# A change to a kernel

A Trainium2 kernel in Tile. Each change is traced through the code before it is run; then its result is given, and at the end why.

## The kernel

This version passes the check below. Parts that the changes do not touch are left out, as marked.

~~~python
from contextlib import ExitStack
from functools import partial
from itertools import chain
import concourse.bass as bass
import concourse.tile as tile
from concourse import mybir
from concourse._compat import with_exitstack
from concourse.hw_specs import get_activation_tables
from concourse.masks import make_identity
F32 = mybir.dt.float32
F32R = mybir.dt.float32r
AF = mybir.ActivationFunctionType
ALU = mybir.AluOpType
AX = mybir.AxisListType
PSUM = bass.MemoryType.PSUM
DRAM = bass.MemoryType.DRAM
@with_exitstack
def conv_preact_kernel(
    ctx: ExitStack,
    tc: tile.TileContext,
    x: bass.AP,
    conv_wt: bass.AP,
# ... lines 23 to 29 left out
):
    nc = tc.nc
    B, C, H, W = x.shape
    G = 8
    GC = C // G
    P = 128
    NH = H // P
    K = 5
    KK = K * K
    NL = C * KK
    PAD = K // 2
    HP = H + 2 * PAD
    NS = 8
    EPS = 1e-5
    SW = 32
    NST = W // SW
    SP = SW + 2 * PAD
    CI = 8
    CX = 128
    JG = 4
    LAG = 1
    RP = P + 2
    CT = (W + 2) * RP
    QC = 4
    QW = W // (P // QC)
    QG = 4
    RT = 2
    NT = P // (RT * C)
    RD = RT + 2
    RU = 16
    SA = 3
    XA = 5
    NU = H // RU
    LAG1 = 2
    const = ctx.enter_context(tc.tile_pool(name="const", bufs=1))
    dram = ctx.enter_context(tc.tile_pool(name="dram", bufs=1, space=DRAM))
    hs = [dram.tile([NST, HP, C, SP], F32, name=f"hs{b}") for b in range(B)]
    hst = [[dram.tile([C, CT], F32, name=f"hst{b}_{h}") for h in range(NH)] for b in range(B)]
    hsl = [[dram.tile([C, 2, CT], F32, name=f"hsl{b}_{h}") for h in range(NH)] for b in range(B)]
    CP = H * W + 1024
    x1s = [dram.tile([C, CP], F32, name=f"x1s{b}") for b in range(B)]
    sls = [dram.tile([C, CP], F32, name=f"sls{b}") for b in range(B)]
    ones = const.tile([P, P], F32, name="ones")
    nc.vector.memset(ones, 1.0 / P)
    mhalf = const.tile([P, G], F32, name="mhalf")
    nc.vector.memset(mhalf, -0.5)
    ub = const.tile([P, 1], F32, name="ub")
    ubrow = const.tile([1, C, NS], F32, name="ubrow")
    for s in range(NS):
        nc.vector.memset(ubrow[:, :, s : s + 1], 3.5 - s)
    ident = const.tile([P, P], F32, name="ident")
    make_identity(nc, ident)
    sel = const.tile([C, C, NS], F32, name="sel")
    nc.vector.tensor_copy(sel, ident[0:C, 0:C].unsqueeze(2).to_broadcast([C, C, NS]))
    onec = const.tile([P, 1], F32, name="onec")
    nc.vector.memset(onec, 1.0)
    flag = const.tile([1, 1], mybir.dt.int32, name="flag")
    gsel_sb = const.tile([P, G], F32, name="gsel_sb")
    nc.sync.dma_start(gsel_sb, gsel)
    bias_sb = const.tile([P, 1], F32, name="bias_sb")
    nc.sync.dma_start(bias_sb[0 : 6 * C], bias_w)
    nc.sync.dma_start(bias_sb[6 * C : P], bias_w[0 : P - 6 * C])
    wm = const.tile([P, K, C, K], F32, name="wm")
    KT = 6 * C + 1
    wn = const.tile([KT, K, C, K], F32R, name="wn")
    wt = const.tile([P, RD, 3, RT, C], F32, name="wt")
    nc.gpsimd.memset(wt, 0.0)
    ws = const.tile([RD * C, 3, RT, C], F32, name="ws")
    nc.gpsimd.memset(ws, 0.0)
    zrow = const.tile([C, W], F32, name="zrow")
    nc.gpsimd.memset(zrow, 0.0)
    edge = const.tile([P, 5], F32, name="edge")
    stat1 = ctx.enter_context(tc.tile_pool(name="stat1", bufs=1))
    st1 = [const.tile([P, G, NH * (W // CX), 6], F32, name=f"st1_{b}") for b in range(B)]
    def group_stats(pool, psum, st, name):
        mv = pool.tile([P, G, 2], F32, name=f"mv_{name}", tag="mv")
        for g in range(G):
            nc.vector.bn_aggr(mv[:, g, :], st[:, g].rearrange("p n s -> p (n s)"))
        mps = psum.tile([P, G], F32, name=f"mps_{name}", tag="qp")
        nc.tensor.matmul(mps, lhsT=ones, rhs=mv[:, :, 0], start=True, stop=True)
        mean = pool.tile([P, G], F32, name=f"mean_{name}", tag="mean")
        nc.vector.tensor_copy(mean, mps)
        d = pool.tile([P, G], F32, name=f"d_{name}", tag="d")
        nc.vector.tensor_sub(d, mv[:, :, 0], mean)
        nc.vector.tensor_mul(d, d, d)
        nc.vector.tensor_add(d, d, mv[:, :, 1])
        vps = psum.tile([P, G], F32, name=f"vps_{name}", tag="qp")
        nc.tensor.matmul(vps, lhsT=ones, rhs=d, start=True, stop=True)
        var = pool.tile([P, G], F32, name=f"var_{name}", tag="var")
        nc.vector.tensor_scalar(var, vps, EPS, None, ALU.add)
        rstd = pool.tile([P, G], F32, name=f"rstd_{name}", tag="rstd")
        nc.gpsimd.tensor_tensor(rstd, var, mhalf, ALU.pow)
        return mean, rstd
    def spline(f, t, r1, s2, s1):
        nc.scalar.activation(r1, t, AF.Relu, bias=1.0, scale=-1.0)
        nc.scalar.activation(s2, t, AF.Square, bias=2.0, scale=-1.0)
        nc.scalar.activation(s1, r1, AF.Square, scale=2.0)
        nc.vector.tensor_scalar(t, t, 2.0, 2.0, ALU.min, ALU.subtract)
        nc.vector.tensor_mul(s2, s2, t)
        nc.vector.tensor_mul(s1, s1, r1)
        nc.vector.tensor_add(f, s2, s1)
    def scales(b, psum):
        def small(n, name):
            return stat1.tile([P, n], F32, name=f"{name}_{b}", tag=name)
        mv = stat1.tile([P, G, 2], F32, name=f"mv_{b}", tag="mv")
        for g in range(G):
            nc.vector.bn_aggr(mv[:, g, :], st1[b][:, g].rearrange("p n s -> p (n s)"))
        yield
        ps = psum()[:, 0:G]
        nc.tensor.matmul(ps, lhsT=ones, rhs=mv[:, :, 0], start=True, stop=True)
        yield
        mean, d, rstd = small(G, "mean"), small(G, "d"), small(G, "rstd")
        q = stat1.tile([P, 6], F32, name=f"q_{b}", tag=f"q{b}")
        nc.vector.tensor_sub(d, mv[:, :, 0], ps)
        nc.vector.tensor_mul(mean, gsel_sb, ps)
        nc.vector.reduce_sum(q[:, 1:2], mean, AX.X)
        yield
        nc.scalar.activation(d, d, AF.Square)
        yield
        ps = psum()[:, 0:G]
        nc.tensor.matmul(ps, lhsT=ones, rhs=d, start=True, stop=False)
        nc.tensor.matmul(ps, lhsT=ones, rhs=mv[:, :, 1], start=False, stop=True)
        yield
        nc.vector.tensor_scalar(rstd, ps, EPS, None, ALU.add)
        yield
        nc.gpsimd.tensor_tensor(rstd, rstd, mhalf, ALU.pow)
        nc.gpsimd.tensor_mul(rstd, rstd, gsel_sb)
        yield
        nc.vector.reduce_sum(q[:, 0:1], rstd, AX.X)
        nc.vector.tensor_scalar(q[:, 1:2], q[:, 1:2], q[:, 0:1], -1.0, ALU.mult, ALU.mult)
        for k in range(2):
            nc.vector.tensor_scalar(q[:, 2 + k : 3 + k], q[:, k : k + 1], 2.5, None, ALU.mult)
        yield
        ps = psum()[:, 0:2]
        nc.tensor.matmul(
            ps, lhsT=sel.rearrange("p c s -> p (c s)"), rhs=q[0:C, 2:4], start=True, stop=True
        )
        yield
        nc.vector.tensor_copy(q[:, 4:5], ps[:, 0:1])
        nc.vector.tensor_add(q[:, 5:6], ps[:, 1:2], ub)
        sc[b] = tuple(q[:, k : k + 1] for k in (0, 1, 4, 5))
        yield
    sc = {}
    nrm = [const.tile([P, 2, G], F32, name=f"nrm{b}") for b in range(B)]
    NIM = 3
    def norm_tiles(prep):
        xps = [prep.tile([P, QC, W + 2 * PAD], F32, name=f"xp{h}", bufs=1) for h in range(NH)]
        tts, his, los = [
            [prep.tile([P, NH, QG, RP], d, name=f"{v}{n}", bufs=1) for n in range(2)]
            for v, d in (("tt", F32), ("hi", F32R), ("lo", F32R))
        ]
        for t in (*tts, *xps):
            nc.gpsimd.memset(t, 0.0)
        for t in (*his, *los):
            nc.gpsimd.memset(t.bitcast(F32), 0.0)
        return prep, xps, tts, his, los
    zero = const.tile([PAD * C, max(RP, NST * SP)], F32, name="zero")
    nc.vector.memset(zero, 0.0)
    zpad = const.tile([P, QC, PAD], F32, name="zpad")
    nc.vector.memset(zpad, 0.0)
    def normalize(b, ptr, tiles, held=None, copier=None):
        prep, xps, tts, his, los = tiles
        copier = copier or nc.scalar.copy
        for e in (0, HP - PAD):
            for r in range(PAD):
                nc.sync.dma_start(
                    hs[b][:, e + r].rearrange("s c w -> c s w"),
                    zero[0:C, 0 : NST * SP].rearrange("c (s w) -> c s w", s=NST),
                )
        for h in range(NH):
            for w in (0, (W + 1) * RP):
                nc.sync.dma_start(hst[b][h][:, w : w + RP], zero[0:C, 0:RP])
                nc.sync.dma_start(
                    hsl[b][h][:, :, w : w + RP].rearrange("c t r -> (c t) r"), zero[:, 0:RP]
                )
        moves = []
        def move():
            for f in [f for i, f in moves if i <= 0]:
                f()
            moves[:] = [(i - 1, f) for i, f in moves if i > 0]
        def load(q, h):
            if held is None and q < C // QC:
                nc.sync.dma_start(
                    xps[h][:, :, PAD : PAD + W],
                    x[b, q * QC : (q + 1) * QC, h * P : (h + 1) * P, :].rearrange(
                        "c p w -> p c w"),
                )
        def put_rows(q, h, hsp):
            r0 = PAD + h * P
            nc.sync.dma_start(
                hs[b][:, r0 : r0 + P, q * QC : (q + 1) * QC, :].rearrange(
                    "s r c w -> r s (c w)"),
                hsp.rearrange("p s c w -> p s (c w)"),
            )
        def put_columns(q, n):
            g0 = n * QG
            for h in range(NH):
                for to, ti, t in ((hst, 0, tts[n]), (hsl, 0, his[n]), (hsl, 1, los[n])):
                    d = to[b][h]
                    m = 2 if to is hsl else 1
                    t = t if t.dtype == F32 else t.bitcast(F32)
                    nc.sync.dma_start(
                        bass.AP(
                            tensor=d.tensor,
                            offset=d.offset + q * QC * m * CT + ti * CT + (1 + g0) * RP,
                            ap=[[QW * RP, W // QW], [m * CT, QC], [1, QG * RP]],
                        ),
                        t[:, h].rearrange("p g r -> p (g r)"),
                    )
        def border(t):
            nc.scalar.copy(t[:, 1, :, 0:1], t[:, 0, :, P : P + 1])
            nc.scalar.copy(t[:, 0, :, RP - 1 :], t[:, 1, :, 1:2])
        hts = {}
        def rows(q):
            for h in range(NH):
                xp = xps[h] if held is None else held[h][:, q * QC : (q + 1) * QC]
                hsp = prep.tile([P, NST, QC, SP], F32, name=f"hsp{b}_{q}_{h}", tag="hsp")
                ht = prep.tile([P, QW, W // QW, QC], F32, name=f"ht{b}_{q}_{h}", tag=f"ht{h}")
                hts[q, h] = ht
                for k in range(QC // GC):
                    g = q * (QC // GC) + k
                    kc = slice(k * GC, (k + 1) * GC)
                    how = dict(scale=nrm[b][:, 0, g : g + 1], bias=nrm[b][:, 1, g : g + 1])
                    nc.scalar.activation(
                        hsp[:, :, kc, :].rearrange("p s c w -> p c s w"),
                        bass.AP(
                            tensor=xp.tensor, offset=xp.offset + k * GC * (W + 2 * PAD),
                            ap=[xp.ap[0], [W + 2 * PAD, GC], [SW, NST], [1, SP]],
                        ),
                        AF.Identity, **how,
                    )
                    if k == QC // GC - 1:
                        nc.scalar.copy(hsp[:, 0, :, 0:PAD], zpad)
                        nc.scalar.copy(hsp[:, NST - 1, :, PAD + SW :], zpad)
                        moves.append((4, partial(put_rows, q, h, hsp)))
                    yield
                    nc.scalar.activation(
                        ht[:, :, :, kc].rearrange("p g w c -> p c w g"),
                        xp[:, kc, PAD : PAD + W].rearrange("p c (w g) -> p c w g", g=QW),
                        AF.Identity, **how,
                    )
                    if k == QC // GC - 1:
                        moves.append((4, partial(load, q + 1, h)))
                    yield
        def columns(q, n, h):
            tp = ptr.tile([P, QG, P], F32, name=f"tp{b}_{q}_{n}_{h}", tag="tp")
            def copy(t, to):
                to(t[:, h, :, 1 : 1 + P], tp)
                if h == 0:
                    to(t[:, 1, :, 0:1], tp[:, :, P - 1 :])
                else:
                    to(t[:, 0, :, RP - 1 :], tp[:, :, 0:1])
            for k in range(QG):
                nc.tensor.transpose(
                    tp[:, k, :], hts[q, h][:, n * QG + k].rearrange("p w c -> p (w c)"), ident
                )
            yield
# ... lines 287 to 289 left out
            nc.vector.tensor_sub(
                los[n][:, h, :, 1 : 1 + P], tp, his[n][:, h, :, 1 : 1 + P].bitcast(F32)
            )
            if h == NH - 1:
                moves.append((5, partial(border, los[n])))
                moves.append((9, partial(put_columns, q, n)))
            yield
            yield
# ... lines 298 to 302 left out
        for _ in rows(0):
# ... lines 304 to 320 left out
    with tc.tile_pool(name="prep0", bufs=2) as prep, tc.tile_pool(
        name="pre", bufs=1
    ) as pre, tc.tile_pool(
        name="xin", bufs=3
    ) as xin, tc.tile_pool(name="stat", bufs=2) as stat, tc.tile_pool(
        name="pstat", bufs=1, space=PSUM
    ) as pstat, tc.tile_pool(name="ptr0", bufs=3, space=PSUM) as ptr0:
        tiles = norm_tiles(prep)
        held = [pre.tile([P, C, W + 2 * PAD], F32, name=f"held{h}") for h in range(NH)]
        def load_x(n):
            b, h = divmod(n, NH)
            if b == 0:
                t = held[h][:, :, PAD : PAD + W]
                nc.gpsimd.memset(held[h][:, :, 0:PAD], 0.0)
                nc.gpsimd.memset(held[h][:, :, PAD + W :], 0.0)
            else:
                t = xin.tile([P, C, W], F32, name=f"xin_{n}", tag="xin")
            nc.sync.dma_start(t, x[b, :, h * P : (h + 1) * P, :].rearrange("c p w -> p c w"))
            return t
        loaded = [load_x(n) for n in range(5)]
        wr = pre.tile([P, NL], F32, name="wr")
# ... lines 342 to 346 left out
        wnr = pre.tile([KT, NL], F32, name="wnr")
# ... lines 348 to 357 left out
        sw = pre.tile([P, 3, 9, nm], F32, name="sw")
        ss = pre.tile([P, 3, 9, nm], F32, name="ss")
# ... lines 360 to 368 left out
        bw = pre.tile([nm, 9, nm], F32, name="bw")
        nc.sync.dma_start(bw, base_w)
        ups = pstat.tile([P, 1], F32, name="ups", tag="hps")
# ... lines 372 to 377 left out
        wps = pstat.tile([1, NL], F32, name="wps", tag="wps")
        def prepare0():
            def places(t):
                return t.rearrange("p (c m d) -> p m c d", c=C, m=K)
            wp = pre.tile([KT, K, C, K], F32, name="wp")
# ... lines 383 to 385 left out
            whi = pre.tile([KT, K, C, K], F32R, name="whi")
# ... lines 387 to 390 left out
            aw = pre.tile([P, 2, NL], F32, name="aw")
            nc.scalar.activation(aw[:, 0], wr, AF.Square)
            nc.scalar.activation(aw[0:KT, 1], wnr, AF.Square)
            times = pre.tile([KT, 1], F32, name="times")
# ... lines 395 to 399 left out
        def prepare1():
            nc.gpsimd.tensor_mul(sw, sw, ss)
            wc = pre.tile([P, 3, nm], F32, name="wc")
# ... lines 403 to 407 left out
            wb1 = pre.tile([nm, nm], F32, name="wb1")
# ... lines 409 to 416 left out
        hm = pre.tile([P, B * NH], F32, name="hm")
        xq = pre.tile([P, C, W], F32R, name="xq")
        idr = pre.tile([P, P], F32R, name="idr")
        nc.scalar.copy(idr, ident)
        ahead = iter(())
        for b in range(B):
            st = stat.tile([P, G, NH * (GC if b == 0 else 1), 6], F32, name=f"st0_{b}", tag=f"st0{min(b, 1)}")
            for hf in range(NH):
# ... lines 425 to 438 left out
                sq = pstat.tile([P, W], F32, name=f"sq_{n}", tag="sq")
# ... lines 440 to 450 left out
            ms = stat.tile([P, 2], F32, name=f"ms_{b}", tag="ms")
# ... lines 452 to 463 left out
            if b == 0:
                ahead = normalize(0, ptr0, tiles, held, nc.vector.tensor_copy)
                next(ahead)
        for _ in ahead:
            pass
        hm1 = pre.tile([P, 1], F32, name="hm1")
        nc.vector.tensor_reduce(hm1, hm, AX.X, ALU.max)
        hps = pstat.tile([1, P], F32, name="hps", tag="hps")
        nc.tensor.matmul(hps, lhsT=hm1, rhs=ident, start=True, stop=True)
        bd = pre.tile([1, 3], F32, name="bd")
        nc.vector.tensor_reduce(bd[:, 0:1], hps, AX.X, ALU.max)
        nc.vector.tensor_scalar(bd[:, 0:1], bd[:, 0:1], 9.0, 1.0, ALU.mult, ALU.add)
        nc.vector.tensor_reduce(bd[:, 1:2], wps, AX.X, ALU.max)
        nc.vector.tensor_mul(bd[:, 2:3], bd[:, 0:1], bd[:, 1:2])
        nc.vector.tensor_scalar(bd[:, 2:3], bd[:, 2:3], 40.0 * 40.0, None, ALU.is_lt)
        nc.vector.tensor_copy(flag, bd[:, 2:3])
    def in_order(first, last):
        for i in nc.cur_bb.bb.instructions[first:]:
            if isinstance(i, (mybir.BassTileRelease, mybir.BassTilePoolBoundary)):
                continue
            if i.engine in last:
                behind(i, last[i.engine])
            last[i.engine] = i.name
        return last
    def behind(i, name):
        tc.add_manual_dep(
            i, name,
            mybir.DependencyInfo(
                mybir.DependencyClass.NoSync, mybir.DependencyReason.DATA
            ),
            reason="order",
        )
    def newest(engine):
        return [i for i in nc.cur_bb.bb.instructions if i.engine == engine][-1]
    SPE, ACTE = mybir.EngineType.SP, mybir.EngineType.Activation
    def layer0(shift):
        arm = "g" if shift else ""
        marks = {}
        first = len(nc.cur_bb.bb.instructions)
        with tc.tile_pool(name=f"prep{arm}", bufs=2) as prep, tc.tile_pool(
            name=f"im{arm}", bufs=NIM
        ) as imp, tc.tile_pool(name=f"l0{arm}", bufs=2) as l0, tc.tile_pool(
            name=f"nd{arm}", bufs=3
        ) as ndp, tc.tile_pool(name=f"x1{arm}", bufs=3) as x1p, tc.tile_pool(name=f"ptr{arm}", bufs=1, space=PSUM) as ptr, tc.tile_pool(
            name=f"plog{arm}", bufs=3, space=PSUM
        ) as plog, tc.tile_pool(name=f"prc{arm}", bufs=1, space=PSUM) as prc:
            ans = [imp.tile([KT, CI * RP], F32R, name=f"an{n}{arm}", bufs=1) for n in range(NIM)]
# ... lines 511 to 516 left out
            strips = [(b, hf, s) for b in range(B) for hf in range(NH) for s in range(NST)]
            nci = SW // CI
            def load_im(n):
                b, hf, s = strips[n // nci]
                j0 = s * SW + n % nci * CI
                run = CI * RP - 2
                am = imp.tile([P, CI * RP], F32, name=f"am{n}{arm}", tag="am")
                d = hst[b][hf]
                for dj in range(3):
                    nd = 3 if dj < 2 else 2
                    nc.sync.dma_start(
                        am[dj * 3 * C : dj * 3 * C + nd * C, 0:run],
                        bass.AP(
# ... lines 530 to 535 left out
                for r in (0, 2 * C):
                    nc.sync.dma_start(
                        an.bitcast(F32)[r : r + 2 * C, 0:run],
                        bass.AP(
# ... lines 540 to 542 left out
                    )
                return am, an
            def load_u(n):
                b, hf, s = strips[n]
                u = l0.tile([P, K, C, SP], F32, name=f"u_{n}{arm}", tag="u")
                for m in range(K):
                    r0 = hf * P + m
                    nc.sync.dma_start(u[:, m], hs[b][s, r0 : r0 + P])
                return u
            def load_xc(n):
                b, hf, s = strips[n]
                xc = x1p.tile([P, C, CX], F32, name=f"xc_{n}{arm}", tag="xc")
                nc.sync.dma_start(
                    xc, x[b, :, hf * P : (hf + 1) * P, s * SW : s * SW + CX].rearrange(
                        "c p w -> p c w")
                )
                return xc
            waiting, later = [], []
            def after(k, f, *args):
                later.append([k, partial(f, *args)])
            def step():
                due = [f for k, f in later if k == 0]
                later[:] = [[k - 1, f] for k, f in later if k > 0]
                for f in due:
                    f()
            def sums():
                nd, j, e, done = waiting.pop(0)
                nc.vector.tensor_reduce(
                    nd[:, :, j : j + JG, :], e.rearrange("p t j m c d -> p t j c m d"),
                    AX.XY, ALU.add,
                )
                if done is not None:
                    done()
            def finish(n, nd, xc):
                after(LAG + 2, seed, n, nd, xc)
            def seed(n, nd, xc):
                r = prc.tile([P, SW, C], F32, name=f"r_{n}{arm}", tag="r")
                nc.scalar.activation(r, nd[:, 0], AF.Ln)
                nc.scalar.activation(r, r, AF.Exp, scale=-1.0)
                after(1, divide, n, nd, xc, r)
            def divide(n, nd, xc, r):
                nc.vector.tensor_mul(nd[:, 0], nd[:, 0], r)
                nc.vector.scalar_tensor_tensor(r, nd[:, 0], 2.0, r, ALU.subtract, ALU.mult)
                nc.vector.tensor_mul(nd[:, 1], nd[:, 1], r)
                after(LAG + 3, apply, n, nd, xc)
            def apply(n, nd, xc):
                w0 = strips[n][2] * SW % CX
                v = xc[:, :, w0 : w0 + SW]
                nc.gpsimd.tensor_sub(v, v, nd[:, 1].rearrange("p j c -> p c j"))
                if w0 + SW == CX:
                    after(2, statistics, n, xc)
            def statistics(n, xc):
                b, hf, s = strips[n]
                k = hf * (W // CX) + s * SW // CX
                for g in range(G):
                    nc.vector.bn_stats(
                        st1[b][:, g, k, :],
                        xc[:, g * GC : (g + 1) * GC, :].rearrange("p c w -> p (c w)"),
                    )
                after(2, store, n, xc)
            def store(n, xc):
                b, hf, s = strips[n]
                c0 = s * SW + SW - CX
                v = x1s[b][:, 0 : H * W].rearrange("c (p w) -> p c w", w=W)
                nc.scalar.dma_start(v[hf * P : (hf + 1) * P, :, c0 : c0 + CX], xc)
            nc.scalar.add_instruction(
# ... lines 609 to 616 left out
            us = [load_u(0)]
            ims.append(load_im(1))
            nxc, xc = load_xc(0), None
            ahead = iter(())
            for n, (b, hf, s) in enumerate(strips):
                if (hf, s) == (0, 0):
                    for _ in ahead:
                        pass
                    ahead = normalize(b + 1, ptr, tiles) if b + 1 < B else iter(())
                    if b == B - 1:
                        first_scales = scales(0, lambda: ptr.tile(
                            [P, QG, P], F32, name=f"ps0{arm}", tag="tp"
                        )[:, 0])
                last = (hf, s) == (NH - 1, NST - 1)
                if last:
                    for _ in ahead:
                        pass
                u = us.pop(0)
                if s * SW % CX == 0:
                    xc = nxc
                nd = ndp.tile([P, 2, SW, C], F32, name=f"nd_{n}{arm}", tag="nd")
                for j in range(0, SW, JG):
                    if j % CI == 0:
                        k = n * nci + j // CI
                        if k + 2 < len(strips) * nci:
                            ims.append(load_im(k + 2))
                        am, an = ims.pop(0)
                    if j == SW // 2:
                        if n + 1 < len(strips):
                            us.append(load_u(n + 1))
                        if s * SW % CX == 2 * SW and n + 2 < len(strips):
                            nxc = load_xc(n + 2)
                    e = l0.tile([P, 2, JG, K, C, K], F32, name=f"e_{n}_{j}{arm}", tag="e", bufs=LAG + 3)
                    for j1 in range(0, JG, 2):
                        lg = plog.tile([P, 2, 512], F32, name=f"lg_{n}_{j}_{j1}{arm}", tag="lg")
# ... lines 652 to 662 left out
                        if shift:
                            mx = l0.tile([P, 2, C], F32, name=f"mx_{n}_{j}_{j1}{arm}", tag="mx")
# ... lines 665 to 674 left out
                            nc.scalar.activation(ev, ev, AF.Exp)
                        else:
                            nc.scalar.activation(ev, lg[:, :, :NL], AF.Exp)
                    uv = bass.AP(
                        tensor=u.tensor, offset=u.offset + j,
                        ap=[u.ap[0], [1, JG], [SP, K * C], [1, K]],
                    )
                    nc.gpsimd.tensor_tensor(
                        e[:, 1].rearrange("p j m c d -> p j (m c) d"),
                        e[:, 0].rearrange("p j m c d -> p j (m c) d"), uv, ALU.mult,
                    )
                    done = partial(finish, n, nd, xc) if j + JG == SW else None
                    waiting.append((nd, j, e, done))
                    if len(waiting) > LAG:
                        sums()
                    step()
                    next(ahead, None)
                    if b == B - 1 and j == 0 and s > 0:
                        next(first_scales, None)
                if n == 0:
                    for t in sls:
                        for r in (0, H + 1):
                            nc.sync.dma_start(t[:, r * W : (r + 1) * W], zrow)
                if n == len(strips) - NST // 2:
                    marks[SPE] = newest(SPE).name
                if n == len(strips) - 2:
                    marks[ACTE] = newest(ACTE).name
            while waiting:
                sums()
            while later:
                step()
            return in_order(first, {}), marks
    def layer1(arm, last, marks):
        first = len(nc.cur_bb.bb.instructions)
        with ExitStack() as pools:
            def pool(name, bufs=1, **kw):
                return pools.enter_context(tc.tile_pool(name=f"{name}{arm}", bufs=bufs, **kw))
            def temps(name):
                p = pool(name)
                return [p.tile([P, RU // 2 + 1, W], F32, name=f"{name}{k}{arm}") for k in range(3)]
            def fixed(name, shape, n=1):
                p = pool(name)
                t = [p.tile(shape, F32, name=f"{name}{k}{arm}") for k in range(n)]
                return t
            XT, FT = [P, RU + 1, W], [P, RU + 2, W + 2]
            xt0, tmp0, xsp = fixed("xta", XT), temps("ta"), pool("xs", XA)
            f0, xrp = fixed("fa", FT), pool("xr", LAG1 + 2)
            tmp1, xt1, f1 = temps("tb"), fixed("xtb", XT), fixed("fb", FT)
            sl = fixed("sl", [RD * C, RU // RT, W + 2], 2)
            xtt, fb = xt0 + xt1 + fixed("xtc", XT), f0 + f1 + fixed("fc", FT)
            pad = fixed("pad", [P, W + 2])[0]
            pstat = pool("pstat1", space=PSUM)
            py = pool("py", 4, space=PSUM)
            units = [(b, u) for b in range(B) for u in range(NU)]
            def rows(t, dims, r):
                return bass.AP(tensor=t.tensor, offset=t.offset + r * W, ap=dims)
            def span(u):
                return 1 if u == 0 else 2, RU + 1 if u == NU - 1 else RU + 2
            def load_x(n):
                b, u = units[n]
                lo, hi = span(u)
                nc.sync.dma_start(
                    xtt[n % 3][:, 0 : hi - lo, :],
                    rows(x1s[b], [[CP, C], [0, NS], [1, (hi - lo) * W]], u * RU - 1 + lo),
                )
            def load_rows(n, p, name):
                b, u = units[n]
                t = p.tile([P, 2, W], F32, name=f"{name}_{n}{arm}", tag=name)
                for g in range(2):
                    nc.sync.dma_start(t[:, g], rows(x1s[b], [[W, 8], [CP, C], [1, W]], u * RU + 8 * g))
                return t
            def silu(n, t):
                b, u = units[n]
                nc.scalar.activation(t, t, AF.Silu, scale=sc[b][0], bias=sc[b][1])
            def put_silu(n, t):
                b, u = units[n]
                for g in range(2):
                    nc.sync.dma_start(
                        rows(sls[b], [[W, 8], [CP, C], [1, W]], 1 + u * RU + 8 * g), t[:, g]
                    )
            def load_silu(n):
                b, u = units[n]
                for d in range(RD):
                    nc.sync.dma_start(
                        sl[n % 2][d * C : (d + 1) * C, :, 1 : W + 1],
                        rows(sls[b], [[CP, C], [RT * W, RU // RT], [1, W]], u * RU + d),
                    )
            def features(n):
                b, u = units[n]
                lo, hi = span(u)
                mid = (lo + hi + 1) // 2
                for (a, z), tmp in (((lo, mid), tmp0), ((mid, hi), tmp1)):
                    xt = xtt[n % 3][:, a - lo : z - lo]
                    nc.scalar.activation(xt, xt, AF.Abs, scale=sc[b][2], bias=sc[b][3])
                    spline(fb[n % 3][:, a:z, 1 : W + 1], xt, *(t[:, 0 : z - a, :] for t in tmp))
            def halo(n):
                b, u = units[n]
                f = fb[n % 3]
                if u == 0:
                    nc.gpsimd.tensor_copy(f[:, 0, :], pad)
                else:
                    nc.sync.dma_start(f[:, 0:2, :], fb[(n - 1) % 3][:, RU : RU + 2, :])
                if u == NU - 1:
                    nc.gpsimd.tensor_copy(f[:, RU + 1, :], pad)
            waiting = []
            def put():
                b, u, yp, xr = waiting.pop(0)
                nc.vector.scalar_tensor_tensor(xr, yp, bias_sb, xr, ALU.add, ALU.add)
                for g in range(2):
                    nc.sync.dma_start(
                        rows(out[b], [[W, 8], [H * W, C], [1, W]], u * RU + 8 * g), xr[:, g]
                    )
            def outputs(n, xr):
                b, u = units[n]
                yp = py.tile([P, 2, W], F32, name=f"yp_{n}{arm}", tag="yp")
                M = RT * C
                for k, (d, e) in enumerate((d, e) for d in range(RD) for e in range(3)):
                    for t in range(NT):
                        nc.tensor.matmul(
                            yp[t * M : (t + 1) * M],
                            lhsT=wt[:, d, e].rearrange("p r o -> p (r o)"),
                            rhs=fb[n % 3][:, t * RT + d : t * RT + d + 9 : 8, e : e + W],
                            start=k == 0, stop=False,
                        )
                for e in range(3):
                    for t in range(NT):
                        nc.tensor.matmul(
                            yp[t * M : (t + 1) * M],
                            lhsT=ws[:, e].rearrange("p r o -> p (r o)"),
                            rhs=sl[n % 2][:, t : t + NT + 1 : NT, e : e + W],
                            start=False, stop=e == 2,
                        )
                waiting.append((b, u, yp, xr))
            more = chain(*(
                scales(b, lambda: pstat.tile([P, 8], F32, name=f"ps{arm}", tag="ps"))
                for b in range(1, B)
            ))
            load_x(0)
            ss = [load_rows(n, xsp, "xs") for n in range(XA)]
            load_x(1)
            nc.gpsimd.tensor_copy(pad, edge[:, 4:5].to_broadcast([P, W + 2]))
            for t in fb:
                for e in (0, W + 1):
                    nc.gpsimd.tensor_copy(
                        t[:, :, e : e + 1],
                        edge[:, 4:5].unsqueeze(2).to_broadcast([P, RU + 2, 1]),
                    )
            for t in sl:
                for e in (0, W + 1):
                    nc.gpsimd.memset(t[:, :, e : e + 1], 0.0)
            features(0)
            first_silu = len(nc.cur_bb.bb.instructions)
            for n in range(SA):
                t = ss.pop(0)
                silu(n, t)
                put_silu(n, t)
            load_silu(0)
            made = []
            for n in range(len(units)):
                if n > 0:
                    next(more, None)
                    features(n)
                if n + 2 < len(units):
                    load_x(n + 2)
                halo(n)
                for m, t in made:
                    put_silu(m, t)
                made = []
                if n + SA < len(units):
                    t = ss.pop(0)
                    silu(n + SA, t)
                    made.append((n + SA, t))
                if n + XA < len(units):
                    ss.append(load_rows(n + XA, xsp, "xs"))
                xr = load_rows(n, xrp, "xr")
                if len(waiting) >= LAG1:
                    put()
                if n + 1 < len(units):
                    load_silu(n + 1)
                outputs(n, xr)
            while waiting:
                put()
            order = {e: i for e, i in last.items() if e not in marks}
            in_order(first, order | marks)
            behind(
                next(i for i in nc.cur_bb.bb.instructions[first_silu:] if i.engine == ACTE),
                last[ACTE],
            )
# ... lines 863 to 870 left out
def kernel(x, L0_conv_conv_w, L0_conv_conv_b, L1_conv_base_weight, L1_conv_spline_weight,
# ... lines 872 to 875 left out
    C = 16
    def taps(w):
        w = np.asarray(w)
        w = w.reshape(C, C, 9, 3, 3, -1).transpose(3, 1, 2, 5, 4, 0)
        return w.reshape(3 * C, 9, -1, 3 * C)
    cw = np.asarray(L0_conv_conv_w)
    gsel = np.zeros((128, 8), np.float32)
    gsel[np.arange(128), np.arange(128) % C // 2] = 1.0
    ins = {
# ... lines 885 to 890 left out
        "bias_w": np.tile(np.asarray(L1_conv_bias_weight), 6).reshape(-1, 1),
# ... lines 892 to 895 left out
    for name, a in ins.items():
        a = np.ascontiguousarray(a)
        arrays[f"in_{name}_dram"] = a
        args.append(
            nc.dram_tensor(f"in_{name}_dram", a.shape, F32, kind="ExternalInput").ap()
        )
    args.append(nc.dram_tensor("out_0_dram", ins["x"].shape, F32, kind="ExternalOutput").ap())
    with tile.TileContext(nc) as tc:
        conv_preact_kernel(tc, *args)
    r = run_bass_kernel_spmd(nc, [arrays], core_ids=[0])
    return r.results[0]["out_0_dram"]
~~~

## The check

Each version is built for the chip and then run in the instruction-level simulator with its race detector on. The run must end, and the outputs must be finite and agree with the reference within bounds. A version can fail by a data race, a semaphore race, a deadlock, NaN or inf, wrong values, a read of memory that it has not written, or a refusal by the build. The simulator fills memory that was never written with NaN and refuses most reads of bytes that still belong to an earlier tile. Tile gives a tile its slot at its first write; tiles of one tag take their slots in the order in which the code first writes them, while other ready work may be reordered; a deadlock over slots is found when the kernel is built. The race detector takes semaphore waits and drains, with what follows from them, as order. Queue order serves between TensorE's matmuls and transposes, except in the row-tile case below; on another engine it does not order a compute instruction's write after an earlier compute instruction's read, whatever the distance. It also counts as data races, when nothing orders them, two engines on one PSUM bank and 32-partition quadrant, reads included; two matmuls from different row tiles of one tiling mode into one bank and quadrant; and two Pool instructions in which different Q7 cores both read or both write the same 16 partitions, the cores being counted from each operand's start partition. A wait on an engine's compute instruction covers its earlier compute instructions. Most reads of SBUF or PSUM bytes last written under another tensor's name are refused, padding included.

## Change 1, to the kernel above

~~~diff
--- before.py
+++ after.py
@@ -58,7 +58,7 @@
     RD = RT + 2
     RU = 16
     SA = 3
-    XA = 5
+    XA = 4
     NU = H // RU
     LAG1 = 2
     const = ctx.enter_context(tc.tile_pool(name="const", bufs=1))
@@ -624,9 +624,8 @@
                         pass
                     ahead = normalize(b + 1, ptr, tiles) if b + 1 < B else iter(())
                     if b == B - 1:
-                        first_scales = scales(0, lambda: ptr.tile(
-                            [P, QG, P], F32, name=f"ps0{arm}", tag="tp"
-                        )[:, 0])
+                        bank = ptr.tile([P, QG, P], F32, name=f"ps{arm}", tag="tp")
+                        first_scales = [scales(k, partial(lambda k: bank[:, k], k)) for k in range(2)]
                 last = (hf, s) == (NH - 1, NST - 1)
                 if last:
                     for _ in ahead:
@@ -689,8 +688,8 @@
                         sums()
                     step()
                     next(ahead, None)
-                    if b == B - 1 and j == 0 and s > 0:
-                        next(first_scales, None)
+                    if b == B - 1 and j % (SW // 2) == 0 and s > 0:
+                        next(first_scales[j // (SW // 2)], None)
                 if n == 0:
                     for t in sls:
                         for r in (0, H + 1):
@@ -716,12 +715,12 @@
                 p = pool(name)
                 t = [p.tile(shape, F32, name=f"{name}{k}{arm}") for k in range(n)]
                 return t
-            XT, FT = [P, RU + 1, W], [P, RU + 2, W + 2]
-            xt0, tmp0, xsp = fixed("xta", XT), temps("ta"), pool("xs", XA)
-            f0, xrp = fixed("fa", FT), pool("xr", LAG1 + 2)
-            tmp1, xt1, f1 = temps("tb"), fixed("xtb", XT), fixed("fb", FT)
-            sl = fixed("sl", [RD * C, RU // RT, W + 2], 2)
-            xtt, fb = xt0 + xt1 + fixed("xtc", XT), f0 + f1 + fixed("fc", FT)
+            XT = [P, RU + 1, W]
+            xt0, tmp0 = fixed("xta", XT), temps("ta")
+            ssp, xrp = pool("ss", 2), pool("xr", XA + LAG1 + 2)
+            tmp1, xt1 = temps("tb"), fixed("xtb", XT)
+            ring = fixed("ring", [P, 3 * RU + 2, W + 2])[0]
+            sl, xtt = fixed("sl", [RD * C, RU // RT, W + 2], 2), xt0 + xt1 + fixed("xtc", XT)
             pad = fixed("pad", [P, W + 2])[0]
             pstat = pool("pstat1", space=PSUM)
             py = pool("py", 4, space=PSUM)
@@ -730,22 +729,32 @@
                 return bass.AP(tensor=t.tensor, offset=t.offset + r * W, ap=dims)
             def span(u):
                 return 1 if u == 0 else 2, RU + 1 if u == NU - 1 else RU + 2
-            def load_x(n):
+            def halves(u):
+                lo, hi = span(u)
+                mid = (lo + hi + 1) // 2
+                return lo, ((lo, mid), (mid, hi))
+            def place(n):
                 b, u = units[n]
-                lo, hi = span(u)
+                return (2 * (b % 2) + u) % 3 * RU
+            def load_x(n, half):
+                b, u = units[n]
+                lo, hs = halves(u)
+                a, z = hs[half]
                 nc.sync.dma_start(
-                    xtt[n % 3][:, 0 : hi - lo, :],
-                    rows(x1s[b], [[CP, C], [0, NS], [1, (hi - lo) * W]], u * RU - 1 + lo),
-                )
-            def load_rows(n, p, name):
+                    xtt[n % 3][:, a - lo : z - lo, :],
+                    rows(x1s[b], [[CP, C], [0, NS], [1, (z - a) * W]], u * RU - 1 + a),
+                )
+            def load_rows(n):
                 b, u = units[n]
-                t = p.tile([P, 2, W], F32, name=f"{name}_{n}{arm}", tag=name)
+                t = xrp.tile([P, 2, W], F32, name=f"xr_{n}{arm}", tag="xr")
                 for g in range(2):
                     nc.sync.dma_start(t[:, g], rows(x1s[b], [[W, 8], [CP, C], [1, W]], u * RU + 8 * g))
                 return t
             def silu(n, t):
                 b, u = units[n]
-                nc.scalar.activation(t, t, AF.Silu, scale=sc[b][0], bias=sc[b][1])
+                to = ssp.tile([P, 2, W], F32, name=f"ss_{n}{arm}", tag="ss")
+                nc.scalar.activation(to, t, AF.Silu, scale=sc[b][0], bias=sc[b][1])
+                return to
             def put_silu(n, t):
                 b, u = units[n]
                 for g in range(2):
@@ -759,41 +768,49 @@
                         sl[n % 2][d * C : (d + 1) * C, :, 1 : W + 1],
                         rows(sls[b], [[CP, C], [RT * W, RU // RT], [1, W]], u * RU + d),
                     )
-            def features(n):
+            def features(n, between):
                 b, u = units[n]
-                lo, hi = span(u)
-                mid = (lo + hi + 1) // 2
-                for (a, z), tmp in (((lo, mid), tmp0), ((mid, hi), tmp1)):
+                lo, hs = halves(u)
+                r0 = place(n)
+                for k, ((a, z), tmp) in enumerate(zip(hs, (tmp0, tmp1))):
+                    if k == 1:
+                        between()
                     xt = xtt[n % 3][:, a - lo : z - lo]
                     nc.scalar.activation(xt, xt, AF.Abs, scale=sc[b][2], bias=sc[b][3])
-                    spline(fb[n % 3][:, a:z, 1 : W + 1], xt, *(t[:, 0 : z - a, :] for t in tmp))
+                    spline(
+                        ring[:, r0 + a : r0 + z, 1 : W + 1], xt, *(t[:, 0 : z - a, :] for t in tmp)
+                    )
             def halo(n):
                 b, u = units[n]
-                f = fb[n % 3]
+                r0 = place(n)
                 if u == 0:
-                    nc.gpsimd.tensor_copy(f[:, 0, :], pad)
-                else:
-                    nc.sync.dma_start(f[:, 0:2, :], fb[(n - 1) % 3][:, RU : RU + 2, :])
+                    nc.gpsimd.tensor_copy(ring[:, r0, :], pad)
+                elif r0 == 0:
+                    nc.sync.dma_start(ring[:, 0:2, :], ring[:, 3 * RU : 3 * RU + 2, :])
                 if u == NU - 1:
-                    nc.gpsimd.tensor_copy(f[:, RU + 1, :], pad)
+                    nc.gpsimd.tensor_copy(ring[:, r0 + RU + 1, :], pad)
             waiting = []
-            def put():
-                b, u, yp, xr = waiting.pop(0)
-                nc.vector.scalar_tensor_tensor(xr, yp, bias_sb, xr, ALU.add, ALU.add)
-                for g in range(2):
-                    nc.sync.dma_start(
-                        rows(out[b], [[W, 8], [H * W, C], [1, W]], u * RU + 8 * g), xr[:, g]
-                    )
+            def put(lag=LAG1):
+                if len(waiting) >= lag:
+                    b, u, yp, xr = waiting[0]
+                    nc.vector.scalar_tensor_tensor(xr, yp, bias_sb, xr, ALU.add, ALU.add)
+            def store(lag=LAG1):
+                if len(waiting) >= lag:
+                    b, u, yp, xr = waiting.pop(0)
+                    for g in range(2):
+                        nc.sync.dma_start(
+                            rows(out[b], [[W, 8], [H * W, C], [1, W]], u * RU + 8 * g), xr[:, g]
+                        )
             def outputs(n, xr):
                 b, u = units[n]
                 yp = py.tile([P, 2, W], F32, name=f"yp_{n}{arm}", tag="yp")
-                M = RT * C
+                M, r0 = RT * C, place(n)
                 for k, (d, e) in enumerate((d, e) for d in range(RD) for e in range(3)):
                     for t in range(NT):
                         nc.tensor.matmul(
                             yp[t * M : (t + 1) * M],
                             lhsT=wt[:, d, e].rearrange("p r o -> p (r o)"),
-                            rhs=fb[n % 3][:, t * RT + d : t * RT + d + 9 : 8, e : e + W],
+                            rhs=ring[:, r0 + t * RT + d : r0 + t * RT + d + 9 : 8, e : e + W],
                             start=k == 0, stop=False,
                         )
                 for e in range(3):
@@ -807,53 +824,50 @@
                 waiting.append((b, u, yp, xr))
             more = chain(*(
                 scales(b, lambda: pstat.tile([P, 8], F32, name=f"ps{arm}", tag="ps"))
-                for b in range(1, B)
+                for b in range(2, B)
             ))
-            load_x(0)
-            ss = [load_rows(n, xsp, "xs") for n in range(XA)]
-            load_x(1)
+            for half in range(2):
+                load_x(0, half)
+            xr = [load_rows(n) for n in range(XA)]
+            for half in range(2):
+                load_x(1, half)
             nc.gpsimd.tensor_copy(pad, edge[:, 4:5].to_broadcast([P, W + 2]))
-            for t in fb:
-                for e in (0, W + 1):
-                    nc.gpsimd.tensor_copy(
-                        t[:, :, e : e + 1],
-                        edge[:, 4:5].unsqueeze(2).to_broadcast([P, RU + 2, 1]),
-                    )
+            for e in (0, W + 1):
+                nc.gpsimd.tensor_copy(
+                    ring[:, :, e : e + 1],
+                    edge[:, 4:5].unsqueeze(2).to_broadcast([P, 3 * RU + 2, 1]),
+                )
             for t in sl:
                 for e in (0, W + 1):
                     nc.gpsimd.memset(t[:, :, e : e + 1], 0.0)
-            features(0)
+            features(0, put)
             first_silu = len(nc.cur_bb.bb.instructions)
             for n in range(SA):
-                t = ss.pop(0)
-                silu(n, t)
-                put_silu(n, t)
-            load_silu(0)
+                put_silu(n, silu(n, xr[n]))
             made = []
             for n in range(len(units)):
+                if n % 2:
+                    next(more, None)
                 if n > 0:
-                    next(more, None)
-                    features(n)
-                if n + 2 < len(units):
-                    load_x(n + 2)
+                    features(n, put)
                 halo(n)
                 for m, t in made:
                     put_silu(m, t)
                 made = []
+                load_silu(n)
+                if n + 2 < len(units):
+                    load_x(n + 2, 0)
                 if n + SA < len(units):
-                    t = ss.pop(0)
-                    silu(n + SA, t)
-                    made.append((n + SA, t))
+                    made.append((n + SA, silu(n + SA, xr[n + SA])))
                 if n + XA < len(units):
-                    ss.append(load_rows(n + XA, xsp, "xs"))
-                xr = load_rows(n, xrp, "xr")
-                if len(waiting) >= LAG1:
-                    put()
-                if n + 1 < len(units):
-                    load_silu(n + 1)
-                outputs(n, xr)
-            while waiting:
-                put()
+                    xr.append(load_rows(n + XA))
+                if n + 2 < len(units):
+                    load_x(n + 2, 1)
+                store()
+                outputs(n, xr[n])
+            for _ in range(LAG1):
+                put(1)
+                store(1)
             order = {e: i for e, i in last.items() if e not in marks}
             in_order(first, order | marks)
             behind(
~~~

### Trace

1. The hunks in order.
 - XA goes from 5 to 4.
 - In layer0 at b == B-1, one `bank` tile (ptr, tag "tp") is made, and `first_scales` becomes a list of `scales(0)` and `scales(1)`, with regions bank[:, 0] and bank[:, 1].
 - Their `next` calls now fall at j = 0 and j = 16, for s > 0.
 - In layer1, pools xs, fa, fb and fc go; ss (2) and ring [P, 50, 258] come, and xr goes from 4 to 8.
 - `load_x` is split in halves, `place` gives ring offsets, and `silu` writes a new ss tile.
 - `features` calls `between`, and `halo` copies only at r0 == 0.
 - `put` splits into `put` and `store`.
 - `outputs` reads ring.
 - `more` starts at b = 2 and is advanced on odd n, and the loop is reordered.

2. Space in layer1. Before, xs and xr took 5·2048 + 4·2048 = 18432 B and the f tiles 3·18·258·4 = 55728 B, in all 74160 B. After, ss and xr take 2·2048 + 8·2048 = 20480 B and ring takes 50·258·4 = 51600 B, in all 72080 B. The need shrinks.

3. Ring contents. Is each row a unit reads its own?
 - Unit 0: r0 = 0. Features write rows 1..17 and halo pads row 0.
 - Unit 1: r0 = 16. It writes 18..33; rows 16 and 17 come from unit 0.
 - Unit 2: r0 = 32. It writes 34..49.
 - Unit 3: r0 = 0. It copies 48..49 into 0..1.
 - Unit 15: r0 = 0. It writes 2..16 and pads row 17.
 - b = 1, u = 0: r0 = 32. It pads row 32 and writes 33..49, disjoint from unit 15's rows 0..17; halo(15), which reads rows 48..49, was traced earlier.
 - b = 1, u = 1: r0 = 0. It copies 48..49.
 
 Border columns 0 and 257 are set over all 50 rows. The contents hold.

4. xr and ss. At iteration n, `load_rows(n + 4)` takes the slot of xr_{n-4}, whose `store` was traced at n-2. `put` overwrites xr_{n-2} in place, but `silu` read it at n-5. The first three ss tiles are each followed by `put_silu`; ss_3 is made at n = 0 and put at n = 1. At the tail, waiting holds two units and two put(1)/store(1) pairs empty it. Closed.

5. `load_silu(n)` reads sls rows up to u·16 + 17, so it needs unit n+1. By then the puts reach n+2. Closed. Halved `load_x` puts row a at index a - lo, as before, and `xtt[(n + 2) % 3]` was last used by features(n-1).

6. PSUM in the new `bank`. Group 1's start=True clears has_written bits over the bank, by the Trainium skill's page on PSUM, but not data. Each start/continue pair stands inside one step, with no yield between, and `in_order(first, {})` keeps PE in program order. So no partial sum is lost. DVE reads and PE writes touch one tensor in one bank, and Tile serialises such pairs within a tensor. At b == B-1, `ahead` is empty, so no transpose asks for "tp" meanwhile.

7. When is `st1[1]` complete? B is not printed. If B is 4, it was filled during b = 1 and shortly after, well before b = 3. For `more`, sc is set at the tenth `next`: sc[2] at n = 19 (needed at 29), sc[3] at n = 39 (needed at 45). Fine for B = 4. The pacing raises no fault there.

8. SBUF tiles inside `scales`. The two generators now alternate: at s = 1, j = 0 scales(0) takes step 1; at s = 1, j = 16 scales(1) takes step 1; at s = 2, j = 0 scales(0) takes step 2. Which tags do they share? `stat1 = ... tile_pool(name="stat1", bufs=1)`. `mv = stat1.tile([P, G, 2], F32, name=f"mv_{b}", tag="mv")` has a tag without b. `small` uses `tag=name`, so "mean", "d" and "rstd" are shared too. Only q has its own, `tag=f"q{b}"`.

9. Can mv_1 get a slot? Its first write is the DVE bn_aggr of scales(1), step 1. With bufs = 1 it needs the release of mv_0. The release depends on every accessor of mv_0, among them:
 - step 2: `matmul(ps, lhsT=ones, rhs=mv[:, :, 0])`;
 - step 3: `nc.vector.tensor_sub(d, mv[:, :, 0], ps)`, on DVE;
 - step 5: `matmul(... rhs=mv[:, :, 1], start=False, stop=True)`.
 
 All three are traced after scales(1) step 1.

10. Could the scheduler move mv_1's bn_aggr behind them? `return in_order(first, {}), marks` walks all layer0 instructions and adds a dependency from each to the previous one on its engine. So on DVE the step-3 `tensor_sub` of scales(0), traced at s = 3, j = 0, must follow bn_aggr into mv_1, traced at s = 1, j = 16. The cycle is: bn_aggr(mv_1) waits for release(mv_0); release(mv_0) waits for tensor_sub(d_0, mv_0); tensor_sub waits through the DVE order chain for bn_aggr(mv_1). The release also waits for the step-5 matmul, behind d_0. No line breaks it.

11. Was this present before? The old code ran one generator in layer0 and the others one after another through `chain`, so mv_0's accessors all preceded mv_1's first write. The diff interleaves them without touching stat1 or its tags. The tags "d", "mean" and "rstd" repeat the fault: d_1's first write at step 3 precedes scales(0)'s step 4 and 5 uses of d_0. There the DVE sub into d_1 waits for d_0's release, which needs PE step 5; that step's result feeds later steps only, but the matmul stands behind scales(1)'s step-2 matmul in PE order, which itself reads mv_1. The mv cycle comes first in any case.

12. Left out: the bodies around load_im, normalize, prepare0 and prepare1, and the start of layer0. None changes stat1's bufs or the tags in `scales`, which is printed whole.

13. Weighing. The ring, xr, ss and bank accesses close. The cycle over the single "mv" slot, together with the forced DVE order, holds on every schedule and for any B that runs both generators, and it is met while the kernel is built, before any value is computed. The forecast is a deadlock over slots found by the build.

Verdict before the run: it deadlocks (chance of passing: 4 in 100).

### Result

The version deadlocked.

~~~text
DeadlockException: Deadlock detected!
Tile mv_1_9992 (needed by I-9993, InstBNStatsAggregate from kernel.py::136) is waiting for a slot of tag 'mv' of pool 'stat1' (bufs=1); all of that tag's slots are held by mv_0_9901.
Tile e_50_0_10070 (needed by I-10076, InstActivation from kernel.py::676) is waiting for a slot of tag 'e' of pool 'l0' (bufs=4); all of that tag's slots are held by e_49_16_9977, e_49_20_10001, e_49_24_10033, e_49_28_10048.
Tile lg_50_4_2_10094 (needed by I-10095, InstMatmult from kernel.py::653) is waiting for a slot of tag 'lg' of pool 'plog' (bufs=3); all of that tag's slots are held by lg_50_0_0_10071, lg_50_0_2_10077, lg_50_4_0_10088.
Tile am203_10102 (needed by I-10103, InstDMACopy from kernel.py::527) is waiting for a slot of tag 'am' of pool 'im' (bufs=3); all of that tag's slots are held by am200_9965, am201_10027, am202_10064.
If the tiles on a line above must be live at the same time, raise bufs= for their tag or give some of them another tag.
  line 917, in kernel: with tile.TileContext(nc) as tc:
~~~

## Trying a fix

Steps 9 and 10 found it: the message's mv_1, needed at line 136, waits for the only 'mv' slot, held by mv_0. Step 11's "mean", "d" and "rstd" share the slip. Each interleaved generator needs its own slot, so all four tags take b % 2.

~~~diff
--- before.py
+++ after.py
@@ -131,6 +131,6 @@
     def scales(b, psum):
         def small(n, name):
-            return stat1.tile([P, n], F32, name=f"{name}_{b}", tag=name)
-        mv = stat1.tile([P, G, 2], F32, name=f"mv_{b}", tag="mv")
+            return stat1.tile([P, n], F32, name=f"{name}_{b}", tag=f"{name}{b % 2}")
+        mv = stat1.tile([P, G, 2], F32, name=f"mv_{b}", tag=f"mv{b % 2}")
         for g in range(G):
             nc.vector.bn_aggr(mv[:, g, :], st1[b][:, g].rearrange("p n s -> p (n s)"))
~~~

With separate tags, scales(1) waits for no slot of scales(0); later batches run one after another and reuse closed slots. The cost is 64 B for mv and 3·32 B for the small tiles, 160 B per partition, which layer0 must hold besides its pools. What remains is a fault the build never reached, in the shared bank or in the ring of layer1; steps 3 to 6 hold on a recount, so a pass is likely. Chance of passing: 80 in 100.

The patched version passed the check.

The run confirms that separate slots end the deadlock; the patched version was not run on a chip. It cures the fault, keeps the interleaving and gives up 160 B per partition. No run tested the four tags apart. The cause's "share the slip" and "all four tags" are false for "mean": mean_0's last read, in step 3 of scales(0), precedes mean_1's first write. That tag could stay shared.

## Why change 1 failed

The rule, from the task text and `bufs=1` of `stat1`: tiles of one tag take the slot at their first writes, in code order, and the next tile waits until every access to the previous one is done. Before the change, layer0 ran `scales(0)` alone and `chain` ran the others in sequence, so each tile's last access preceded the next tile's first write.

On a chip. The build stops while the instructions are being ordered, so no program exists and nothing reaches a chip.

The trace in hindsight. The trace's forecast was right. Steps 8 to 10 decided it, naming tag, slot holder and the forced DVE order.

Step 11 is false in 'The tags "d", "mean" and "rstd" repeat the fault': "mean" is safe.

The tiles of d and of rstd do overlap. For d the step leans on a matmul that "itself reads mv_1". With mv cured, d_1 would likely still block by another link: the step-4 Square of d_0 stands on ACT behind an Exp needing an e slot, which only sums behind d_1 on DVE free (not run). For rstd, scales(0)'s step-8 `reduce_sum` closes the cycle on DVE directly. The patched version removes both.

The message fits step 7's B = 4.

To carry over. When a change interleaves generators that once ran one after another, list each tile tag they share and, where its slots are too few for one tile of each generator, compare the first write of the later tile with the last access of the earlier one, counting any forced per-engine order.
